# A change to a kernel

A Trainium2 kernel in Tile. Each change is traced through the code before it is run; then its result is given, and at the end why.

## The inputs

From the reference program:

~~~python
kernel_name = 'mk_seq_preln_d2_jaxref_r8_b7c2e4'
~~~

The reference program's inputs, by name, type and shape:

~~~text
L0_attn_x: float32 [8, 1024, 128]
L0_attn_Wq: float32 [256, 128]
L0_attn_Wkv_down: float32 [64, 128]
L0_attn_Wk_up: float32 [256, 64]
L0_attn_Wv_up: float32 [256, 64]
L0_attn_Wo: float32 [128, 256]
L0_ffn_gate_w: float32 [14, 128]
L0_ffn_w1: float32 [14, 128, 256]
L0_ffn_b1: float32 [14, 256]
L0_ffn_w2: float32 [14, 256, 128]
L0_ffn_b2: float32 [14, 128]
L1_attn_Wq: float32 [128, 128]
L1_attn_Wk: float32 [128, 128]
L1_attn_Wv: float32 [128, 128]
L1_attn_Wo: float32 [128, 128]
L1_ffn_router_w: float32 [8, 128]
L1_ffn_W1: float32 [8, 128, 512]
L1_ffn_b1: float32 [8, 512]
L1_ffn_W2: float32 [8, 512, 128]
L1_ffn_b2: float32 [8, 128]
~~~

## The kernel

This version passes the check below. Parts that the changes do not touch are left out, as marked.

~~~python
from contextlib import ExitStack
from types import SimpleNamespace
import concourse.bass as bass
import concourse.tile as tile
from concourse import mybir
from concourse._compat import with_exitstack
F32 = mybir.dt.float32
BF16 = mybir.dt.bfloat16
U32 = mybir.dt.uint32
AF = mybir.ActivationFunctionType
ALU = mybir.AluOpType
AX = mybir.AxisListType
PSUM = bass.MemoryType.PSUM
P = 128
NB = 8
T = 1024
D = 128
CPB = T // P
NCHUNK = NB * CPB
# ... lines 20 to 36 left out
SUB = 64
LOW = 3e38
PAIR = 2
NPAIR = NCHUNK // PAIR
FEPS = 1e-6
E1, F1 = 8, 512
K1 = F1 // P
CAP1 = 1280
STEPS1 = 29
UNIT = 16
BLK = 512
CPK = BLK // P
NBLK = NB * T // BLK
NT1 = NB * T // TW0 + E1 - 1
NT1_MAIN = 36
ROWS1 = E1 * REG0 + TW0
RW1 = 2 * D + 1
L_W1, L_W2, L_B1, L_B2 = 0, F1, F1 + K1 * D, F1 + K1 * D + K1
L_END = L_B2 + D
C_ID, C_CAUS, C_LOW, C_BD, C_HM, C_I14, C_I8, C_SCAN = 0, 128, 264, 392, 536, 540, 554, 562
C_SEL = 192
C_E0 = 626
C_TW = C_E0 + E0
C_J = C_TW + CAP0 // TW0
C_TOK = C_J + NT0
C_END = C_TOK + NCHUNK
@with_exitstack
def tile_two_layers(
    ctx: ExitStack,
    tc: tile.TileContext,
    x, wq, wkd, wku, wvu, wo0, gate, blob0,
    wq1, wkv1, wo1, router, blob1, consts, out,
):
    nc = tc.nc
    keep = ctx.enter_context(tc.tile_pool(name="keep", bufs=1))
    stat = ctx.enter_context(tc.tile_pool(name="stat", bufs=2))
    xs = []
    for b in range(NB):
        xb = keep.tile([P, CPB, D], F32, name=f"x{b}", tag=f"x{b}")
        xs.append(xb)
    for b in range(2):
        nc.sync.dma_start(out=xs[b], in_=x[b].rearrange("(c p) d -> p c d", p=P))
    cst = keep.tile([P, C_END], F32, name="cst")
    nc.scalar.dma_start(out=cst, in_=consts)
    ident = cst[:, C_ID:C_ID + P]
    causal = cst[:, C_CAUS:C_CAUS + SUB]
    below = cst[:, C_LOW:C_LOW + P]
    blockdiag = cst[:, C_BD:C_BD + H1 * VW]
    headmask = cst[:, C_HM:C_HM + 4]
    select = cst[:, C_SEL:C_SEL + 8 * VW]
    scanmask = cst[:, C_SCAN:C_SCAN + NCHUNK]
    ones = keep.tile([P, P], F32, name="ones")
# ... lines 89 to 94 stand in the diff
    def expert_tables(tab, psum, ptag, counts, ne, nt):
        tot = psum.tile([P, ne], F32, name="tot", tag=ptag)
        nc.tensor.matmul(tot, lhsT=ones, rhs=counts, start=True, stop=True)
        per = CAP0 // TW0
        grid = tab.tile([P, ne, per], F32, name="grid")
        nc.vector.tensor_tensor(
            grid, tot.unsqueeze(2).to_broadcast([P, ne, per]),
            cst[:, C_TW:C_TW + per].unsqueeze(1).to_broadcast([P, ne, per]), ALU.is_gt,
        )
        tiles = tab.tile([P, ne], F32, name="tiles")
        nc.vector.tensor_reduce(tiles, grid, AX.X, ALU.add)
        upto = tab.tile([P, ne], F32, name="upto")
        nc.vector.tensor_tensor_scan(upto, ones[:, :ne], tiles, 0.0, ALU.mult, ALU.add)
        base = tab.tile([P, ne], F32, name="base")
        nc.vector.scalar_tensor_tensor(base, upto, float(-TW0), tot, ALU.mult, ALU.add)
        lead = tab.tile([P, ne + 1], F32, name="lead")
        nc.vector.memset(lead[:, ne:], float(ne * REG0))
        nc.vector.tensor_tensor(lead[:, :ne], base, cst[:, C_E0:C_E0 + ne], ALU.add)
        hop = tab.tile([P, ne], F32, name="hop")
        nc.vector.tensor_tensor(hop, lead[:, 1:], lead[:, :ne], ALU.subtract)
        j = cst[:, C_TOK:C_TOK + 1]
        past, hops = (tab.tile([P, ne], F32, name=name) for name in ("past", "hops"))
        nc.vector.tensor_scalar(past, upto, j, None, ALU.is_le)
        nc.vector.tensor_tensor(hops, past, hop, ALU.mult)
        both = tab.tile([P, 2], F32, name="both")
        nc.vector.tensor_reduce(both[:, 0:1], hops, AX.X, ALU.add)
        nc.vector.scalar_tensor_tensor(both[:, 0:1], j, float(TW0), both[:, 0:1], ALU.mult, ALU.add)
        nc.vector.tensor_scalar(both[:, 0:1], both[:, 0:1], lead[:, 0:1], float(ne * REG0), ALU.add, ALU.min)
        nc.vector.tensor_reduce(both[:, 1:2], past, AX.X, ALU.add)
        nc.vector.tensor_scalar(both[:, 1:2], both[:, 1:2], float(ne - 1), None, ALU.min)
        ps = psum.tile([1, 2, P], F32, name="both_t", tag=ptag)
        for i in range(2):
            nc.tensor.transpose(ps[:, i, :], both[:, i:i + 1], ident)
        row_j, exp_j = (tab.tile([1, nt], mybir.dt.int32, name=name) for name in ("row_j", "exp_j"))
        nc.vector.tensor_copy(row_j, ps[:, 0, :nt])
        nc.vector.tensor_copy(exp_j, ps[:, 1, :nt])
        return SimpleNamespace(exp_j=exp_j, row_j=row_j, base=base, tot=tot, upto=upto)
    def looked_up(table, nt, engine, top):
        held = {}
        def value(j):
            if j not in held:
                n = min(6, nt - j)
                _, values = nc.values_load_multi_w_load_instructions(
                    table[0:1, j:j + n], engines=[engine], min_val=0, max_val=top,
                    skip_runtime_bounds_check_because="the table is clamped where it is made",
# ... lines 140 to 157 left out
    with ExitStack() as ph:
        wts = ph.enter_context(tc.tile_pool(name="a_w", bufs=1))
        work = ph.enter_context(tc.tile_pool(name="a_work", bufs=2))
        stat0 = ph.enter_context(tc.tile_pool(name="a_stat", bufs=2))
        sc = ph.enter_context(tc.tile_pool(name="a_sc", bufs=3, space=PSUM))
        big = ph.enter_context(tc.tile_pool(name="a_big", bufs=3, space=PSUM))
# ... lines 164 to 184 left out
        def load_rest():
# ... lines 186 to 190 left out
            pinned(
# ... lines 192 to 195 left out
                in_=nil.unsqueeze(1).to_broadcast([P, E0, TI0 * D]),
# ... lines 197 to 201 left out
            pinned(
                nc.gpsimd.dma_start,
                out=rows_out[NT0_MAIN * TW0:, :].rearrange("(j p i) d -> p j (i d)", p=P, i=TI0),
                in_=nil.unsqueeze(1).to_broadcast([P, NT0 - NT0_MAIN, TI0 * D]),
# ... lines 206 to 208 left out
        def bank(shape=(P, BLK), name="big"):
            return big.tile(list(shape), F32, name=name, tag="big")
        class Norm:
            def __init__(self, b, c0, n, xn, xt):
                self.b, self.c0, self.n, self.xn, self.xt = b, c0, n, xn, xt
                self.off = stat0.tile([P, n], F32, name=f"off{n}", bufs=3)
                self.st = stat0.tile([P, n, 6], F32, name=f"bnst{n}", bufs=2)
            def stats(self, i, n=2):
                for j in range(i, i + n):
                    nc.vector.bn_stats(self.st[:, j, :], xs[self.b][:, self.c0 + j, :])
                for j in range(i, i + n):
                    nc.vector.bn_aggr(mvs[self.b][:, self.c0 + j, :], self.st[:, j, :])
            def power(self):
                cs = slice(self.c0, self.c0 + self.n)
                ve = stat0.tile([P, self.n], F32, name=f"ve{self.n}")
                nc.vector.tensor_scalar(ve, mvs[self.b][:, cs, 1], LN_EPS, None, ALU.add)
                pinned(nc.gpsimd.tensor_tensor, rstds[self.b][:, cs], ve, mhalf[:, :self.n], ALU.pow)
            def offset(self):
                cs = slice(self.c0, self.c0 + self.n)
                nc.vector.scalar_tensor_tensor(
                    self.off, mvs[self.b][:, cs, 0], -1.0, rstds[self.b][:, cs], ALU.mult, ALU.mult
                )
            def scaled(self, i, shared=False):
                for j in (i, i + 1):
                    c = self.c0 + j
# ... lines 234 to 243 left out
            def turned(self, i, n=CPK):
                tp = bank((P, n, P), "tp")
                for j in range(n):
                    nc.tensor.transpose(tp[:, j, :], self.xn[:, self.c0 + i + j, :], ident)
                c = self.c0 + i
                nc.scalar.copy(self.xt[:, c * P:(c + n) * P], tp.rearrange("p c t -> p (c t)"))
        def combined_weights():
            ps = bank((P, 2, 8 * HD0), "lat")
# ... lines 252 to 254 left out
        def values(b, c2):
            ps = bank((P, 2, 8 * HD0), "val")
# ... lines 257 to 264 left out
        def project(n, of_k, h):
# ... lines 266 to 270 left out
            cols = slice(h * BLK, (h + 1) * BLK)
            ps = bank(name="prj")
            nc.tensor.matmul(ps, lhsT=w[:, g * P:(g + 1) * P], rhs=xT[b][:, cols], start=True, stop=True)
            nc.scalar.copy(dst[n][:, cols], ps)
        def largest(n, qc, kb, hp, pools=(big, big)):
# ... lines 276 to 278 left out
            for h, pool in zip((2 * hp, 2 * hp + 1), pools):
                r = slice(32 * h, 32 * h + 32)
                ps = pool.tile([P, BLK], F32, name="big" if pool is big else "st")
                nc.tensor.matmul(
                    ps, lhsT=qTs[n][r, qc * P:(qc + 1) * P], rhs=kTs[n][r, kb * BLK:(kb + 1) * BLK],
# ... lines 284 to 291 left out
        def spread_rows():
            n, qb, nm = spreading.pop(0)
            ps = bank(name="nmt")
# ... lines 295 to 301 left out
            for i in range(3):
                for h in range(4):
                    row = 32 * h + i
                    nc.sync.dma_start(
                        out=nbs[n][row:row + 1, qb * BLK:(qb + 1) * BLK].rearrange("o (c t) -> o c t", c=CPK),
                        in_=parts[i][CPK * h:CPK * (h + 1), :],
                    )
        def scores(n, qb, kc, heads, e):
            cols = slice(qb * BLK, (qb + 1) * BLK)
            for h, pool in heads:
                r = slice(32 * h, 32 * h + 32)
                r3 = slice(32 * h, 32 * h + 3)
                st = pool.tile([P, BLK], F32, name="st" if pool is sc else "big")
# ... lines 315 to 320 left out
        def weigh(n, qb, kc, e, den, half=None):
            b, g = divmod(n, 2)
            key = (n, qb, den)
            if kc == (1 if den else 0):
                vds[key] = pvd.tile([P, BLK], F32, name="den" if den else "num")
            cols = slice(0, BLK) if half is None else slice(half * BLK // 2, (half + 1) * BLK // 2)
            for h in range(4):
                c0 = (4 * g + h) * HD0
                nc.tensor.matmul(
                    vds[key][32 * h:32 * h + 32, cols],
                    lhsT=ones[:, :HD0] if den else vs[b][:, kc, c0:c0 + HD0], rhs=e[:, h, cols],
                    start=kc == (1 if den else 0), stop=kc == CPB - 1 and half != 0,
                )
        def settle(n, qb, pieces):
# ... lines 335 to 338 left out
            s = work.tile([P, BLK], F32, name="dens", bufs=1)
            nc.scalar.copy(s, vds.pop((n, qb, True)))
            w = BLK // pieces
            def divide(i):
                cols = slice(i * w, (i + 1) * w)
                nc.vector.reciprocal(s[:, cols], s[:, cols])
                pinned(
                    nc.gpsimd.tensor_tensor,
                    out_b[:, g, qb * BLK + i * w:qb * BLK + (i + 1) * w], top[:, cols], s[:, cols], ALU.mult,
                )
            return [lambda i=i: divide(i) for i in range(pieces)]
        def numerator(n, qb):
            s = work.tile([P, BLK], F32, name="nums", bufs=1)
            nc.scalar.copy(s, vds.pop((n, qb, False)))
            tops.append(s)
        moving = []
# ... lines 355 to 357 left out
        class Finish:
            def __init__(self, b, c0, n):
                self.b, self.c0, self.n = b, c0, n
                self.shape = [P, n, E0]
                self.flat = "p c e -> p (c e)"
            def project(self, i, n=CPK):
                b, c0 = self.b, self.c0 + i
                ps = bank((P, n, D), "op")
                for j in range(n):
                    c = c0 + j
# ... lines 368 to 372 left out
                xv = xs[b][:, c0:c0 + n, :]
                nc.vector.tensor_tensor(xv, ps, xv, ALU.add)
            def norm(self):
# ... lines 376 to 380 left out
                return Norm(b, self.c0, self.n, self.xn, xT[b])
            def tile(self, name, shape=None, **kw):
                return stat0.tile([P, CPB, *(shape or self.shape)[2:]], F32, name=name, **kw)[:, :self.n]
            def logits(self):
                lg = bank(self.shape, "lg")
                for j in range(self.n):
                    c = self.c0 + j
                    nc.tensor.matmul(
                        lg[:, j, :], lhsT=xT[self.b][:, c * P:(c + 1) * P], rhs=gate_sb, start=True, stop=True
                    )
                mx = self.tile("mx", [P, self.n])
                nc.vector.tensor_reduce(mx, lg, AX.X, ALU.max)
                self.pr = self.tile("pr")
                nc.vector.tensor_tensor(
                    self.pr, lg, mx.unsqueeze(2).to_broadcast(self.shape), ALU.subtract
                )
            def exponentials(self):
                self.ex = self.tile("ex")
                nc.scalar.activation(self.ex, self.pr, AF.Exp)
            def indices(self):
                return cst[:, C_I14:C_I14 + E0].unsqueeze(1).to_broadcast(self.shape)
            def choose(self, k, cand):
                fi = chosen[:, k, self.b, self.c0:self.c0 + self.n]
                nc.vector.tensor_reduce(fi, cand, AX.X, ALU.min)
                oh = self.tile(f"oh{k}_", bufs=2 - k)
                nc.vector.tensor_tensor(oh, cand, fi.unsqueeze(2).to_broadcast(self.shape), ALU.is_equal)
                return oh
            def first(self):
                cand = self.tile("cand")
                nc.vector.scalar_tensor_tensor(cand, self.pr, 0.0, self.indices(), ALU.is_lt, ALU.max)
                self.oh1 = self.choose(0, cand)
            def second(self):
                rest = self.tile("rest", bufs=1)
                nc.vector.scalar_tensor_tensor(rest, self.oh1, -LOW, self.pr, ALU.mult, ALU.add)
# ... lines 415 to 417 left out
            def third(self):
                cand = self.tile("cand")
                nc.vector.tensor_tensor(
                    cand, self.rest, self.top2.unsqueeze(2).to_broadcast(self.shape), ALU.is_lt
# ... lines 422 to 429 left out
            def softmax(self):
                self.p1, self.p2 = (self.tile(name, [P, self.n]) for name in ("p1", "p2"))
                nc.vector.tensor_reduce(self.p1, self.ex, AX.X, ALU.add)
                nc.vector.reciprocal(self.p1, self.p1)
                nc.vector.tensor_tensor(self.p2, self.e2, self.p1, ALU.mult)
            def weights(self):
# ... lines 436 to 439 left out
                for k, p in enumerate((self.p1, self.p2)):
                    nc.vector.tensor_tensor(shares[:, k, self.b, self.c0:self.c0 + self.n], p, s, ALU.mult)
# ... lines 442 to 462 left out
            def rank(self):
                ps = bank([P, E0, self.n], "rk")
# ... lines 465 to 467 left out
                nc.tensor.matmul(
                    ps.rearrange("p e c -> p (e c)"), lhsT=ones, rhs=self.ahead, start=False, stop=True
# ... lines 470 to 475 left out
            def places(self):
                n, b, c0 = self.n, self.b, self.c0
                ats = [stat0.tile([P, CPB], U32, name=f"at{k}") for k in range(2)]
                for k in range(2):
                    mine = ranks[:, k, b, c0:c0 + n]
                    nc.vector.tensor_reduce(mine, self.picks[k], AX.X, ALU.add)
                    to = self.tile("to", [P, n])
                    nc.vector.scalar_tensor_tensor(
                        to, chosen[:, k, b, c0:c0 + n], float(UNIT * REG0), mine, ALU.mult, ALU.add
# ... lines 485 to 487 left out
                def move(j, k):
                    ins = nc.gpsimd.indirect_dma_start(
                        out=rows_in, out_offset=bass.IndirectOffsetOnAxis(ap=ats[k][:, j:j + 1], axis=0),
                        in_=xn[:, c0 + j, :], in_offset=None,
# ... lines 492 to 496 left out
                moving.extend(lambda j=j, k=k: move(j, k) for k in range(2) for j in range(n))
            def choice(self):
                return [
                    self.logits, self.first, self.exponentials, self.second, self.third, self.fourth,
                    self.exponential2, self.count, self.rank, self.places, self.softmax, self.weights,
# ... lines 502 to 513 left out
        norms = [Norm(0, c0, CPK, xn, xT[0]) for c0 in (0, CPK)]
# ... lines 515 to 518 left out
        for f in norms:
            f.offset()
# ... lines 521 to 532 left out
        beside = [norm.offset, lambda: project(0, False, 1), lambda: norm.scaled(0), lambda: norm.scaled(2)]
# ... lines 534 to 541 left out
        for j in range(LEAD):
# ... lines 543 to 547 left out
            if j % 2:
                for _ in range(2):
# ... lines 550 to 556 left out
        def normalised(h0, norm, stats, power, offset, scaled, turned):
# ... lines 558 to 560 left out
            at(h0 + offset, lambda: norm[0].offset())
# ... lines 562 to 609 left out
        for n, qb in blocks:
            for kc in range(CPB):
                for hp in range(2):
                    quiet = h + LEAD >= STEPS
                    if hp == 0:
                        e = work.tile([P, 4, BLK], F32, name="e", bufs=4)
# ... lines 616 to 634 left out
                    for _ in range(2 if quiet else h % 2):
                        if dividing:
                            dividing.pop(0)()
                    if kc % 2 == 1 and hp == 1:
                        for i in range(4):
                            if not quiet:
                                pinned(nc.gpsimd.tensor_tensor, first[:, i, :], first[:, i, :], e[:, i, :], ALU.add)
                            elif h < STEPS - 1:
                                nc.vector.tensor_tensor(first[:, i, :], first[:, i, :], e[:, i, :], ALU.add)
                    if hp == 1:
                        weighing = (n, qb, kc, e)
                        if kc % 2 == 0:
                            first = e
                        else:
                            summing = (n, qb, kc, first)
                    if moving and (quiet or h % 4 == 2):
                        moving.pop(0)()
# ... lines 652 to 659 left out
        weigh(n, qb, CPB - 2, first, den=True)
# ... lines 661 to 664 left out
        s = work.tile([P, BLK], F32, name="dens", bufs=1)
        num, den = (vds.pop((n, qb, d)) for d in (False, True))
        for i in range(CPK + 1):
            if i < CPK:
                cols = slice(i * P, (i + 1) * P)
                nc.vector.reciprocal(s[:, cols], den[:, cols])
                nc.vector.tensor_tensor(
                    outs[NB - 1, 0][:, n % 2, qb * BLK + i * P:qb * BLK + (i + 1) * P], num[:, cols], s[:, cols],
# ... lines 673 to 678 left out
        norm.offset()
# ... lines 680 to 684 left out
        for piece in f.choice():
            piece()
            if piece == f.exponential2:
                nc.scalar.activation(stat0.tile([P, 1], F32, name="unread0"), ones[:, :1], AF.Gelu)
        for piece in moving:
            piece()
    wts1 = ctx.enter_context(tc.tile_pool(name="c_w", bufs=1, side="right"))
# ... lines 692 to 694 left out
    router_sb = wts1.tile([P, E1], F32, name="router_sb")
# ... lines 696 to 698 left out
    restart1 = wts1.tile([P, E1, CPB + 1], F32, name="restart1")
    vas = [wts1.tile([P, PAIR * H1, 2, 16], F32, name=f"va{i}") for i in range(4)]
    nil1 = wts1.tile([P, TI0, RW1], F32, name="nil1")
    counts1 = keep.tile([P, E1], F32, name="counts1")
# ... lines 703 to 707 left out
    def load_layer1():
# ... lines 709 to 711 left out
        nc.sync.dma_start(out=router_sb, in_=router)
# ... lines 713 to 731 left out
    def warm():
        row = wts1.tile([P, D], F32, name="unread")
# ... lines 734 to 741 left out
    def tiles0(ph, first, last):
        work = ph.enter_context(tc.tile_pool(name="b_work", bufs=2, reuse_waits="tile"))
# ... lines 744 to 746 left out
        if first == 0:
# ... lines 748 to 761 left out
        def stage(j):
            e = expert_of(j)
            t = work.tile([P, 1, B_END], F32, name="wt", bufs=4)
            ins = nc.vector.tensor_copy(t, blob[:, bass.ds(e, 1), :]).ins
            if j == 0:
                behind(ins, last_move[0], mybir.DependencyClass.Sync)
            return t[:, 0, :]
# ... lines 769 to 784 left out
        def output0(j, t, w, g):
            ps = py_ps.tile([P, TI0, D], F32, name="py")
# ... lines 787 to 793 left out
            nc.vector.tensor_tensor(
                y, ps, w[:, B_B2:B_B2 + D].unsqueeze(1).to_broadcast([P, TI0, D]), ALU.add
# ... lines 796 to 801 left out
        def places():
            half = NB // 2 * CPB
            shape = [P, half, E0]
            for b in range(0, NB, NB // 2):
                for k in range(2):
                    bs = slice(b, b + NB // 2)
                    pick = work.tile(shape, F32, name="pick", bufs=1)
                    of_expert = chosen[:, k, bs, :].rearrange("p b c -> p (b c)").unsqueeze(2).to_broadcast(shape)
                    yield lambda: nc.vector.tensor_tensor(
                        pick, of_expert, cst[:, C_I14:C_I14 + E0].unsqueeze(1).to_broadcast(shape), ALU.is_equal
                    )
                    yield lambda: nc.vector.tensor_tensor(
                        pick, pick, tables0.base.unsqueeze(1).to_broadcast(shape), ALU.mult
# ... lines 815 to 825 left out
        ):
            placing = places() if first == 0 else iter(())
            made, ahead = [], [fetch(j) for j in range(first, min(first + 4, last))]
            weights = [stage(j) for j in range(first, first + 2)]
            t = ahead.pop(0)
            ready = [(t, turn(t))]
            for j in range(first, last):
                if j + 4 < last:
                    ahead.append(fetch(j + 4))
                if j + 2 < last:
                    weights.append(stage(j + 2))
# ... lines 837 to 863 left out
    pv = keep.tile([P, E1, NCHUNK], F32, name="pv")
    late = ctx.enter_context(tc.tile_pool(name="late", bufs=1))
    blob_1 = late.tile([P, E1, L_END], F32, name="blob_1")
    where1 = late.tile([P, NCHUNK], U32, name="where1")
    with ExitStack() as ph:
        work = ph.enter_context(tc.tile_pool(name="c_work", bufs=2))
        pa = ph.enter_context(tc.tile_pool(name="c_pa", bufs=4, space=PSUM))
        stat1 = ph.enter_context(tc.tile_pool(name="c_stat", bufs=2))
        pk = ph.enter_context(tc.tile_pool(name="c_pk", bufs=1, space=PSUM))
        pm = ph.enter_context(tc.tile_pool(name="c_pm", bufs=3, space=PSUM))
# ... lines 874 to 876 left out
        PPB = CPB // PAIR
        TP = PAIR * P
        gots, accs, norms, xns, xTs, qks, qms, kks, ams = ({} for _ in range(9))
        states, oTs, os_, atts, rows, xT2s = ({} for _ in range(6))
        def at_pair(p):
            b, i = divmod(p, PPB)
            return b, slice(PAIR * i, PAIR * i + PAIR)
        def tokens_of(p):
            b, cs = at_pair(p)
            return rows[b][:, cs, D:2 * D]
        def stats(p):
            x1 = tokens_of(p)
            st = stat1.tile([P, PAIR, 6], F32, name="bnst1")
            mv = stat1.tile([P, PAIR, 2], F32, name="mv1", bufs=6)
# ... lines 891 to 893 left out
            ve = stat1.tile([P, PAIR], F32, name="ve1")
            nc.vector.tensor_scalar(ve, mv[:, :, 1], LN_EPS, None, ALU.add)
            rs = stat1.tile([P, PAIR], F32, name="rs1", bufs=6)
            ins = tc.keep_in_program_order(nc.gpsimd.tensor_tensor(rs, ve, mhalf[:, :PAIR], ALU.pow)).ins
            if gathered[0] == PAIR * NPAIR:
# ... lines 899 to 902 left out
        def offset(p):
            mv, rs = norms[p]
            off = stat1.tile([P, PAIR], F32, name="off", bufs=4)
            nc.vector.scalar_tensor_tensor(off, mv[:, :, 0], -1.0, rs, ALU.mult, ALU.mult)
            norms[p] = off, rs
# ... lines 908 to 920 left out
        def gather(p, i):
            b, cs = at_pair(p)
            if i == 0:
                gots[p] = work.tile([P, PAIR, 2, D], F32, name="got", bufs=3)
            for k in range(2):
                ins = tc.keep_in_program_order(nc.gpsimd.indirect_dma_start(
                    out=gots[p][:, i, k, :], out_offset=None, in_=rows_out,
                    in_offset=bass.IndirectOffsetOnAxis(
                        ap=found[:, b, k, cs.start + i:cs.start + i + 1], axis=0
# ... lines 930 to 932 left out
        def weigh1(p):
            b, cs = at_pair(p)
            if p % PPB == 0:
# ... lines 936 to 940 left out
            for i in range(PAIR):
                c = cs.start + i
                nc.scalar.mul(accs[p][:, i, :], gots[p][:, i, 0, :], shares[:, 0, b, c:c + 1])
        def combine(p, i):
            b, cs = at_pair(p)
            acc, c = accs[p], cs.start + i
# ... lines 947 to 949 left out
            if i == PAIR - 1:
                nc.vector.tensor_scalar(acc, acc, -100.0, 100.0, ALU.max, ALU.min)
                nc.vector.tensor_tensor(tokens_of(p), xs[b][:, cs, :], acc, ALU.add)
        def transposed(dst, src):
            tp = pm.tile([P, PAIR, P], F32, name="tp", tag="pm")
# ... lines 955 to 957 left out
        def front_norm(p):
            xns[p] = xn = work.tile([P, PAIR, D], F32, name="xn")
            normalise(xn, p)
# ... lines 961 to 963 left out
        def front_project(p):
            qks[p] = qk = work.tile([P, 2, TP], F32, name="qk", bufs=4)
            ps = pm.tile([P, 2, TP], F32, name="qk_ps", tag="pm")
# ... lines 967 to 972 left out
        def keys_values(p):
            ps = pm.tile([P, 2, PAIR, D], F32, name="kv_ps", tag="pm")
            xt = xTs.pop(p)
            for i in range(PAIR):
                cols = slice(i * P, (i + 1) * P)
                nc.tensor.matmul(ps[:, 0, i, :], lhsT=xt[:, cols], rhs=wkv_sb[:, D:], start=True, stop=True)
            for i in range(PAIR):
                cols = slice(i * P, (i + 1) * P)
                nc.tensor.transpose(ps[:, 1, i, :], qks[p][:, 1, cols], ident)
            kks[p] = kk = work.tile([P, PAIR, D], F32, name="kk", bufs=3)
            for s in range(2):
                r = slice(SUB * s, SUB * s + SUB)
                nc.scalar.copy(
                    vas[p % 4][r, :, s, :HD1], ps[r, 0].rearrange("p c (h m) -> p (c h) m", h=H1)
                )
            nc.scalar.copy(kk, ps[:, 1])
# ... lines 989 to 991 left out
        def advance(p, i, s):
            if p % PPB == 0 and i == 0 and s == 0:
                states[p, 0, 0] = no_state
                sums[0] = pk.tile([P, H1 * VW], F32, name="sums")
            if p % PPB == PPB - 1 and i == PAIR - 1 and s == 1:
                return
            r = slice(SUB * s, SUB * s + SUB)
            nc.tensor.matmul(
                sums[0].rearrange("p (h m) -> p h m", h=H1), lhsT=kks[p][r, i, :], rhs=vas[p % 4][r, H1 * i:H1 * i + H1, s, :VW],
                start=p % PPB == 0 and i == 0 and s == 0, stop=True, skip_group_check=True,
# ... lines 1002 to 1006 left out
        def scores1(p):
            ams[p] = am = work.tile([P, 4, PAIR, 4, SUB], F32, name="am")
            shape = [P, PAIR * 4, SUB]
            flat = "p c h t -> p (c h) t"
            ps = [pa.tile([P, PAIR, 4, SUB], F32, name="a") for g in range(4)]
            for g in range(2):
                nc.tensor.matmul(
                    ps[g].rearrange(flat), lhsT=low.rearrange("t s j -> t (s j)"),
                    rhs=later.unsqueeze(1).to_broadcast([SUB, PAIR * 4, SUB]), start=True, stop=True,
                )
            for i in range(PAIR):
                for rows_s, s in halves():
                    cols = slice(i * P + SUB * s, i * P + SUB * s + SUB)
                    for g in range(4):
                        r = slice(32 * g, 32 * g + 32)
                        nc.tensor.matmul(
                            ps[g][rows_s, i], lhsT=qks[p][r, 1, cols], rhs=qms[p][r, :, cols],
                            start=g >= 2, stop=True, skip_group_check=g < 2,
                        )
            for g in range(4):
                if g >= 2:
                    nc.vector.tensor_tensor(
                        am[:, g].rearrange(flat), ps[g].rearrange(flat),
                        causal.unsqueeze(1).to_broadcast(shape), ALU.mult,
                    )
                else:
                    nc.scalar.activation(am[:, g].rearrange(flat), ps[g].rearrange(flat), AF.Relu)
        def within(p):
            oT = pm.tile([P, PAIR, 2, 2, SUB], F32, name="oT", tag="pm")
# ... lines 1036 to 1048 left out
        def turned(p):
            os_[p] = o = pm.tile([P, PAIR, 2, 4, 2, VW], F32, name="o", tag="pm")
            oT = oTs.pop(p)
            for i in range(PAIR):
                for _, s in halves():
# ... lines 1054 to 1058 left out
                            start=i == 0 and s == 0, stop=False, skip_group_check=True,
                        )
                for hi in range(2):
                    nc.tensor.matmul(
                        o[:, i, hi].rearrange("p g s m -> p (g s m)"), lhsT=oT[:, i, hi, :],
                        rhs=select, start=False, stop=True, skip_group_check=True,
                    )
        def divide(p):
            o = os_.pop(p)
            z = work.tile([P, PAIR * H1], F32, name="z")
            nc.vector.tensor_scalar(z, o.rearrange("p c r g s m -> p (c r g s) m")[:, :, HD1], FEPS, None, ALU.add)
            nc.vector.reciprocal(z, z)
            atts[p] = att = work.tile([P, PAIR, 2, 8, HD1], F32, name="att")
            for i in range(PAIR):
                nc.vector.tensor_tensor(
                    att[:, i].rearrange("p s r m -> p r s m"),
                    o[:, i].rearrange("p r g s m -> p (r g) s m")[:, :, :, :HD1],
                    z[:, H1 * i:H1 * i + H1].rearrange("p (r s) -> p r s", s=2).unsqueeze(3).to_broadcast(
                        [P, 8, 2, HD1]
                    ),
                    ALU.mult,
                )
        def att_transposed(p):
            att = atts[p]
            tp = pm.tile([P, PAIR, P], F32, name="tp", tag="pm")
            for i in range(PAIR):
                nc.tensor.transpose(tp[:, i, :], att[:, i].rearrange("p s r m -> p (s r m)"), ident)
            atts[p] = work.tile([P, PAIR, 2, SUB], F32, name="attT")
            nc.scalar.copy(atts[p], tp.rearrange("p c (l t) -> p c l t", l=2))
        def project_out(p):
            attT = atts.pop(p)
            py = pm.tile([P, PAIR, D], F32, name="py", tag="pm")
            for i in range(PAIR):
                for lo in range(2):
                    for r, s in halves():
                        nc.tensor.matmul(
                            py[r, i, :], lhsT=attT[r, i, lo, :], rhs=wo_sb[r, lo, :],
                            start=lo == 0, stop=lo == 1,
                        )
            nc.vector.tensor_tensor(tokens_of(p), py, tokens_of(p), ALU.add)
        def back_norm(p):
            b, cs = at_pair(p)
            if p % PPB == 0:
                xT2s[b] = work.tile([P, T], F32, name="xT2", bufs=1)
            normalise(rows[b][:, cs, :D], p)
# ... lines 1104 to 1110 stand in the diff
                self.shape = [P, n, E1]
# ... lines 1112 to 1123 stand in the diff
                nc.vector.tensor_tensor(
# ... lines 1125 to 1131 stand in the diff
                nc.vector.tensor_reduce(self.top, self.ex, AX.X, ALU.add)
                nc.vector.reciprocal(self.top, self.top)
            def choose(self):
                cand = self.tile("cand1")
                nc.vector.scalar_tensor_tensor(
                    cand, self.pr, 0.0, cst[:, C_I8:C_I8 + E1].unsqueeze(1).to_broadcast(self.shape),
                    ALU.is_lt, ALU.max,
                )
                self.which = self.tile("which", [P, self.n])
                nc.vector.tensor_reduce(self.which, cand, AX.X, ALU.min)
                self.oh = self.tile("oh")
                nc.vector.tensor_tensor(
                    self.oh, cand, self.which.unsqueeze(2).to_broadcast(self.shape), ALU.is_equal
                )
            def count(self):
                n = self.n
                mine, ahead = (stat1.tile([P, E1, CPB + 1], F32, name=name, bufs=1) for name in ("mine", "ahead1"))
                if n < CPB:
                    nc.vector.memset(mine, 0.0)
                nc.vector.tensor_copy(mine[:, :, 0], counts1)
                nc.vector.tensor_copy(mine[:, :, 1:n + 1].rearrange("p e c -> p c e"), self.oh)
                flat = "p e c -> p (e c)"
                nc.vector.tensor_tensor_scan(
                    ahead.rearrange(flat), restart1.rearrange(flat), mine.rearrange(flat), 0.0, ALU.mult, ALU.add
                )
                nc.vector.tensor_copy(counts1, ahead[:, :, CPB])
                self.mine, self.ahead = mine[:, :, 1:n + 1], ahead[:, :, :n]
            def rank(self):
                ps = pm.tile([P, E1, self.n], F32, name="rk", tag="pm")
                flat = "p e c -> p (e c)"
                nc.tensor.matmul(ps.rearrange(flat), lhsT=below, rhs=self.mine, start=True, stop=False)
                nc.tensor.matmul(ps.rearrange(flat), lhsT=ones, rhs=self.ahead, start=False, stop=True)
                self.pick = self.tile("cand1")
                nc.vector.tensor_tensor(self.pick, ps.rearrange("p e c -> p c e"), self.oh, ALU.mult)
            def places(self):
                b, c0, n = self.b, self.c0, self.n
                to = self.tile("to1", [P, n])
                nc.vector.tensor_reduce(to, self.pick, AX.X, ALU.add)
                nc.vector.scalar_tensor_tensor(to, self.which, float(UNIT * REG0), to, ALU.mult, ALU.add)
                cs = slice(b * CPB + c0, b * CPB + c0 + n)
                nc.vector.tensor_scalar(where1[:, cs], to, float(TW0), None, ALU.add)
                moving.extend(lambda c=c: move(rows[b], where1[:, b * CPB:(b + 1) * CPB], c) for c in range(c0, c0 + n))
            def keep_top(self):
                c0 = self.b * CPB + self.c0
                nc.vector.tensor_tensor(
                    pv[:, :, c0:c0 + self.n].rearrange("p e c -> p c e"), self.oh,
                    self.top.unsqueeze(2).to_broadcast(self.shape), ALU.mult,
                )
        moves = set()
        def move(row, at, c):
            ins = nc.gpsimd.indirect_dma_start(
                out=rows1, out_offset=bass.IndirectOffsetOnAxis(ap=at[:, c:c + 1], axis=0),
                in_=row[:, c, :], in_offset=None,
            ).ins
            tc.declare_no_dep(ins, group="rows1", reason="rows are distinct")
            tc.add_to_no_dep_group("rows1", ins)
            moves.add(ins.name)
            last = next(
                i for i in reversed(nc.cur_bb.bb.instructions) if i.engine == ins.engine and i.name not in moves
            )
            behind(ins, last.name)
            since.append(ins.name)
        def gather_to(n):
            for h in range(gathered[0], min(n, PAIR * NPAIR)):
                gather(*divmod(h, PAIR))
            gathered[0] = max(n, gathered[0])
        def stage(p, f, *args):
            if 0 <= p < NPAIR:
                f(p, *args)
        def scatter(n):
            for _ in range(n):
                if moving:
                    moving.pop(0)()
        def combined(p):
            weigh1(p)
            combine(p, 0)
            combine(p, 1)
            stats(p)
        slots = {}
        def planned(t, r, plan):
            pieces = (
                r.logits, r.choose, r.exponentials, r.count, r.softmax, r.rank, r.places, r.keep_top,
            )
            for f, (n, slot) in zip(pieces, plan):
                slots.setdefault((t + n, slot), []).append(f)
        for b in range(NB - 2):
            planned(PPB * b + PPB + 2, Route(b, 0, CPB), (
                (0, 2), (1, 0), (1, 0), (2, 0), (2, 0), (3, 0), (3, 1), (3, 1),
            ))
        planned(NPAIR - 2, Route(NB - 2, 0, CPB), (
            (0, 2), (0, 2), (0, 2), (1, -1), (1, -1), (1, 0), (1, 1), (1, 2),
        ))
# ... lines 1224 to 1230 stand in the diff
        front_norm(0)
        front_transposed(0)
# ... lines 1233 to 1251 stand in the diff
            pieces(t, -1)
            gather_to(12 + 2 * t if t > 2 else (10, 13, 16)[t])
            scattered = 1 if 12 + 2 * t < PAIR * NPAIR else 2
            scatter(scattered)
            stage(t + 2, front_transposed)
            stage(t - 2, att_transposed)
            stage(t + 3, combine, 1)
            stage(t, advance, 0, 0)
            stage(t + 3, stats)
            gather_to(13 + 2 * t if t > 2 else (11, 14, 17)[t])
            scatter(scattered)
            stage(t - 3, back_norm)
            pieces(t, 0)
            stage(t + 1, front_project)
            stage(t, advance, 0, 1)
            pieces(t, 1)
            stage(t - 1, turned)
            stage(t - 1, divide)
            stage(t + 3, offset)
            stage(t - 3, back_transposed)
            stage(t - 2, project_out)
            stage(t, advance, 1, 0)
# ... lines 1274 to 1279 stand in the diff
                    store_nil(e)
            elif t < E1 // 2 + E1:
                e = t - E1 // 2
                nc.scalar.dma_start(out=blob_1[:, e, :], in_=blob1[:, e, :])
        assert not slots
        p = NPAIR - 1
        within(p)
        att_transposed(p - 1)
        offset(p - 2)
        back_norm(p - 2)
        scatter(3)
        turned(p)
        divide(p)
        project_out(p - 1)
        back_transposed(p - 2)
        stats(p - 1)
        att_transposed(p)
        project_out(p)
        stats(p)
        offset(p - 1)
        back_norm(p - 1)
        first, second = (Route(NB - 1, c0, CPB // 2) for c0 in (0, CPB // 2))
        first.logits()
        first.choose()
        first.exponentials()
        offset(p)
        back_norm(p)
        back_transposed(p - 1)
# ... lines 1308 to 1317 stand in the diff
        second.count()
        second.rank()
        second.places()
        scatter(4)
        second.softmax()
        assert not moving
        second.keep_top()
    out_rows = out.rearrange("b t d -> (b t) d")
    with ExitStack() as ph:
        tab = ph.enter_context(tc.tile_pool(name="d_tab", bufs=1, reuse_waits="tile"))
        over = tab.tile([1, 1], mybir.dt.int32, name="over")
        tables = SimpleNamespace()
        def tiles1(main, first, last):
            work = main.enter_context(tc.tile_pool(name="d_work", bufs=2, reuse_waits="tile"))
            px = main.enter_context(tc.tile_pool(name="d_px", bufs=2, space=PSUM, reuse_waits="tile"))
            ph_ps = main.enter_context(tc.tile_pool(name="d_ph", bufs=4, space=PSUM, reuse_waits="tile"))
            py_ps = main.enter_context(tc.tile_pool(name="d_py", bufs=2, space=PSUM, reuse_waits="tile"))
            if first == 0:
                with tc.manual_schedule(engines={mybir.EngineType.PE, mybir.EngineType.DVE}):
                    tables.__dict__.update(expert_tables(tab, px, "px", counts1, E1, NT1).__dict__)
                    most = tab.tile([1, 1], F32, name="most")
                    nc.vector.tensor_reduce(most, tables.tot[0:1, 1:], AX.X, ALU.max)
                    more = tab.tile([1, 1], F32, name="more")
                    nc.vector.tensor_scalar(more, tables.upto[0:1, E1 - 1:], float(-NT1_MAIN), 0.0, ALU.add, ALU.max)
                    nc.vector.scalar_tensor_tensor(over, most, float(-CAP1), more, ALU.add, ALU.max)
            row_of1 = looked_up(tables.row_j, NT1, mybir.EngineType.SP, E1 * REG0)
            expert_of1 = looked_up(tables.exp_j, NT1, mybir.EngineType.DVE, E1 - 1)
            def fetch1(j):
                r = row_of1(j)
                t = work.tile([P, TI0, RW1], F32, name="xr", bufs=6)
                nc.sync.dma_start(
                    out=t.rearrange("p i d -> p (i d)"),
                    in_=rows1[bass.ds(r, TW0), :].rearrange("(p i) d -> p (i d)", i=TI0),
                )
                return t
            def stage1(j):
                e = expert_of1(j)
                t = work.tile([P, 1, L_END], F32, name="wt", bufs=3)
                nc.vector.tensor_copy(t, blob_1[:, bass.ds(e, 1), :])
                return t[:, 0, :]
            def turn1(t):
                ps = px.tile([P, TI0, P], F32, name="px")
                for i in range(TI0):
                    nc.tensor.transpose(ps[:, i, :], t[:, i, :D], ident)
                xt = work.tile([P, TW0], F32, name="xt", bufs=3)
# ... lines 1363 to 1373 left out
            def output1(t, w, g):
                ps = py_ps.tile([P, TI0, D], F32, name="py")
# ... lines 1376 to 1384 left out
                nc.vector.tensor_tensor(
                    y, ps, w[:, L_B2:L_B2 + D].unsqueeze(1).to_broadcast([P, TI0, D]), ALU.add
# ... lines 1387 to 1397 left out
            ):
                made, ahead = [], [fetch1(j) for j in range(first, min(first + 4, last))]
                t = ahead.pop(0)
                ready = [(t, stage1(first), turn1(t))]
                for j in range(first, last):
# ... lines 1403 to 1418 left out
        with tc.If(crowd > 0):
            with ExitStack() as main:
                tiles1(main, NT1_MAIN, NT1)
            dropped(tc, nc, SimpleNamespace(
                pv=pv, ones=ones, below=below, scanmask=scanmask, ident=ident, blob_1=blob_1,
# ... lines 1424 to 1426 left out
def dropped(ph, tc, nc, v):
    res = ph.enter_context(tc.tile_pool(name="e_res", bufs=1))
    work = ph.enter_context(tc.tile_pool(name="e_work", bufs=2))
    psum = ph.enter_context(tc.tile_pool(name="e_ps", bufs=2, space=PSUM))
    ones, pv = v.ones, v.pv
    full = [P, E1, NCHUNK]
    thr = res.tile([P, E1], F32, name="thr")
    nc.vector.memset(thr, 0.0)
    cmp = res.tile(full, F32, name="cmp")
    def wide(t):
        return t.unsqueeze(2).to_broadcast(full)
    def count(t):
        n = work.tile([P, E1], F32, name="n")
        nc.vector.tensor_reduce(n, t, AX.X, ALU.add)
        ps = psum.tile([P, E1], F32, name="pc", tag="pc")
        nc.tensor.matmul(ps, lhsT=ones, rhs=n, start=True, stop=True)
        return ps
    for i in range(STEPS1):
        bit = 0.5 ** i
        cand = work.tile([P, E1], F32, name="candidate")
        nc.vector.tensor_scalar(cand, thr, bit, None, ALU.add)
        nc.vector.tensor_tensor(cmp, pv, wide(cand), ALU.is_ge)
        up = work.tile([P, E1], F32, name="up")
        nc.vector.tensor_scalar(up, count(cmp), float(CAP1), bit, ALU.is_ge, ALU.mult)
        nc.vector.tensor_tensor(thr, thr, up, ALU.add)
    above = res.tile(full, F32, name="above")
    nc.vector.tensor_tensor(above, pv, wide(thr), ALU.is_gt)
    room = work.tile([P, E1], F32, name="room")
    nc.vector.tensor_scalar(room, count(above), -1.0, float(CAP1), ALU.mult, ALU.add)
    at = res.tile(full, F32, name="at")
    nc.vector.tensor_tensor(at, pv, wide(thr), ALU.is_equal)
    flat = "p e c -> p (e c)"
    before = psum.tile(full, F32, name="pc", tag="pc")
    nc.tensor.matmul(before.rearrange(flat), lhsT=v.below, rhs=at.rearrange(flat), start=True, stop=True)
    total = psum.tile(full, F32, name="pc", tag="pc")
    nc.tensor.matmul(total.rearrange(flat), lhsT=ones, rhs=at.rearrange(flat), start=True, stop=True)
    nc.vector.tensor_copy(cmp, v.scanmask.unsqueeze(1).to_broadcast(full))
# ... lines 1464 to 1481 left out
    for blk in range(NBLK):
# ... lines 1483 to 1492 left out
        xt = work.tile([P, BLK], F32, name="xt")
        nc.vector.tensor_copy(xt, tp.rearrange("p c t -> p (c t)"))
        g = work.tile([P, K1, BLK], F32, name="g")
        for k in range(K1):
            ps = psum.tile([P, BLK], F32, name="ph")
            nc.tensor.matmul(ps, lhsT=w[:, L_W1 + k * P:L_W1 + (k + 1) * P], rhs=xt, start=True, stop=True)
            nc.scalar.activation(g[:, k, :], ps, AF.Relu, bias=w[:, L_B1 + k:L_B1 + k + 1])
        py = psum.tile([P, CPK, D], F32, name="py")
# ... lines 1501 to 1507 left out
        nc.vector.tensor_tensor(
            y, py, w[:, L_B2:L_B2 + D].unsqueeze(1).to_broadcast([P, CPK, D]), ALU.add
# ... lines 1510 to 1517 left out
def _constants(np):
# ... lines 1519 to 1530 left out
    c[:, C_I8:C_I8 + E1] = np.arange(E1) / UNIT
# ... lines 1532 to 1537 left out
def kernel(**inputs):
# ... lines 1539 to 1542 left out
    given = {
# ... lines 1544 to 1571 left out
        "blob1": np.concatenate(
            [
                a["L1_ffn_W1"].transpose(1, 0, 2),
                a["L1_ffn_W2"].reshape(E1, K1, P, D).transpose(2, 0, 1, 3).reshape(P, E1, K1 * D),
                a["L1_ffn_b1"].reshape(E1, K1, P).transpose(2, 0, 1),
                np.broadcast_to(a["L1_ffn_b2"], (P, E1, D)),
# ... lines 1578 to 1584 left out
    for name, v in given.items():
        v = np.ascontiguousarray(v)
        arrays[f"in_{name}"] = v
        args.append(nc.dram_tensor(f"in_{name}", v.shape, mybir.dt.from_np(v.dtype), kind="ExternalInput").ap())
    args.append(nc.dram_tensor("out_x", (NB, T, D), F32, kind="ExternalOutput").ap())
# ... lines 1590 to 1593 left out
~~~

## The check

Each version is built for the chip and then run in the instruction-level simulator with its race detector on. The run must end, and the outputs must be finite and agree with the reference within bounds. A version can fail by a data race, a semaphore race, a deadlock, NaN or inf, wrong values, a read of memory that it has not written, or a refusal by the build. The simulator fills memory that was never written with NaN and refuses most reads of bytes that still belong to an earlier tile. Tile gives a tile its slot at its first write; tiles of one tag take their slots in the order in which the code first writes them, while other ready work may be reordered; a deadlock over slots is found when the kernel is built.

## Change 1, to the kernel above

~~~diff
--- before.py
+++ after.py
@@ -89,6 +89,13 @@
     nc.gpsimd.memset(ones, 1.0)
     mhalf = keep.tile([P, CPB], F32, name="mhalf")
     nc.gpsimd.memset(mhalf, -0.5)
+    ones_b = ones.bitcast(BF16)
+    def keep_busy(bank, n):
+        for _ in range(n):
+            nc.tensor.matmul(
+                bank.rearrange("p (a b) -> p a b", a=2), lhsT=ones_b[:, :P],
+                rhs=ones_b.unsqueeze(1).to_broadcast([P, 2, 2 * P]), start=True, stop=True,
+            )
     xT = [None] * NB
     mvs = [keep.tile([P, CPB, 2], F32, name=f"mv{b}", tag=f"mv{b}") for b in range(NB)]
     rstds = [keep.tile([P, CPB], F32, name=f"rs{b}", tag=f"rs{b}") for b in range(NB)]
@@ -1104,7 +1111,18 @@
         def back_transposed(p):
             b, cs = at_pair(p)
             transposed(xT2s[b][:, cs.start * P:cs.stop * P], rows[b][:, cs, :D])
-        moving = []
+        moving, lgs = [], {}
+        def pair_logits(p):
+            b, cs = at_pair(p)
+            if p % PPB == 0:
+                lgs[b] = stat1.tile([P, CPB, E1], F32, name="lgs", bufs=1)
+            lg = pm.tile([P, PAIR, E1], F32, name="lg", tag="pm")
+            for i in range(PAIR):
+                c = cs.start + i
+                nc.tensor.matmul(
+                    lg[:, i, :], lhsT=xT2s[b][:, c * P:(c + 1) * P], rhs=router_sb, start=True, stop=True
+                )
+            nc.vector.tensor_copy(lgs[b][:, cs, :], lg)
         class Route:
             def __init__(self, b, c0, n):
                 self.b, self.c0, self.n = b, c0, n
@@ -1112,12 +1130,15 @@
             def tile(self, name, shape=None):
                 return stat1.tile([P, CPB, *(shape or self.shape)[2:]], F32, name=name, bufs=1)[:, :self.n]
             def logits(self):
-                lg = pm.tile(self.shape, F32, name="lg", tag="pm")
-                for j in range(self.n):
-                    c = self.c0 + j
-                    nc.tensor.matmul(
-                        lg[:, j, :], lhsT=xT2s[self.b][:, c * P:(c + 1) * P], rhs=router_sb, start=True, stop=True
-                    )
+                if self.b in lgs:
+                    lg = lgs[self.b]
+                else:
+                    lg = pm.tile(self.shape, F32, name="lg", tag="pm")
+                    for j in range(self.n):
+                        c = self.c0 + j
+                        nc.tensor.matmul(
+                            lg[:, j, :], lhsT=xT2s[self.b][:, c * P:(c + 1) * P], rhs=router_sb, start=True, stop=True
+                        )
                 mx = self.tile("mx1", [P, self.n])
                 nc.vector.tensor_reduce(mx, lg, AX.X, ALU.max)
                 self.pr = self.tile("pr1")
@@ -1125,7 +1146,7 @@
                     self.pr, lg, mx.unsqueeze(2).to_broadcast(self.shape), ALU.subtract
                 )
             def exponentials(self):
-                self.ex = self.tile("ex1")
+                self.ex = self.pr
                 nc.scalar.activation(self.ex, self.pr, AF.Exp)
             def softmax(self):
                 self.top = self.tile("top", [P, self.n])
@@ -1224,7 +1245,8 @@
         def pieces(t, slot):
             for f in slots.pop((t, slot), ()):
                 f()
-        gather_to(4)
+        keep_busy(pm.tile([P, BLK], F32, name="unread", tag="pm"), 44)
+        gather_to(3)
         combined(0)
         gather_to(6)
         offset(0)
@@ -1233,19 +1255,23 @@
         combined(1)
         gather_to(8)
         front_project(0)
+        offset(1)
+        front_norm(1)
+        keys_values(0)
         combined(2)
         gather_to(9)
-        offset(1)
-        front_norm(1)
+        scores1(0)
         front_transposed(1)
         offset(2)
         store_nil(E1)
         for t in range(NPAIR):
             stage(t + 3, weigh1)
-            stage(t, keys_values)
+            if t:
+                stage(t, keys_values)
             stage(t + 2, front_norm)
             stage(t + 3, combine, 0)
-            stage(t, scores1)
+            if t:
+                stage(t, scores1)
             stage(t - 1, advance, 1, 1)
             stage(t - 1, within)
             stage(t - 3, offset)
@@ -1274,6 +1300,8 @@
             if t == NPAIR - 1:
                 scatter(5)
             stage(t - 2, stats)
+            if t - 3 < NPAIR - PPB:
+                stage(t - 3, pair_logits)
             pieces(t, 2)
             if t < E1 // 2:
                 for e in range(2 * t, 2 * t + 2):
@@ -1308,10 +1336,10 @@
         first.count()
         back_transposed(p)
         first.rank()
+        first.softmax()
         second.logits()
         first.places()
         scatter(4)
-        first.softmax()
         first.keep_top()
         second.choose()
         second.exponentials()
~~~

### Trace

1. The hunks, in order.
- After the `mhalf` memset: `ones_b`, a BF16 view of `ones`, and `keep_busy(bank, n)`.
- New `pair_logits(p)`: PSUM tile `lg` (tag `pm`), SBUF tile `lgs` (pool `stat1`, `bufs=1`), dict `lgs`.
- `Route.logits` reads `lgs[self.b]` if present, else keeps the old matmuls.
- `exponentials`: `self.ex = self.pr`, so Exp runs in place; tag `ex1` disappears.
- Prologue: one `pm` tile with 44 matmuls; `gather_to(4)` becomes `gather_to(3)`; `offset(1)`, `front_norm(1)`, `keys_values(0)` and `scores1(0)` come earlier, with `if t:` guards in the loop.
- Loop: `stage(t - 3, pair_logits)` while `t - 3 < NPAIR - PPB`.
- Tail: `first.softmax()` moves ahead of `second.logits()`.

2. Operands of `keep_busy`. `ones` is [128, 128] F32, 512 bytes per partition, so the BF16 view is [128, 256]. `lhsT=ones_b[:, :P]` is [128, 128]. `rhs` is broadcast to [128, 2, 256], which is 512 moving columns. `bank` is [128, 512] F32, viewed as [128, 2, 256], exactly 2 KiB. The Trainium skill's PSUM page limits a matmul output to one bank of 512 fp32, and this fits with F32 output. Both operands are in SBUF and both are BF16.

3. Are those bytes written and finite? `nc.gpsimd.memset(ones, 1.0)` covers every byte. 1.0 in F32 is 0x3F800000, so the halves are 0 and 1.0 in BF16; all sums are finite. Each matmul has `start=True, stop=True`, so nothing accumulates over old data. The memset of `ones` precedes the matmuls in the program and Tile orders the two.

4. Does the unread tile hold a bank for ever? Its only accessors are 44 TensorE writes, and the release depends on those alone. The next tile that takes this `pm` slot follows them. No bank is added: `pa` 4, `pk` 1 and `pm` 3 make 8.

5. Gathers. `gather_to(3)` issues h = 0, 1, 2: pair 0 complete and half of pair 1. `combined(0)` reads `gots[0][:, i, 0, :]` for i = 0, 1, written by h = 0, 1. `gather_to(6)` adds 3, 4, 5, so pair 1 (h = 2, 3) is complete before `combined(1)`, and pair 2 (4, 5) before `combined(2)`. `gots` has `bufs=3`: h = 6 opens pair 3 in pair 0's slot after `combined(0)`, and h = 8 opens pair 4 in pair 1's slot after `combined(1)`. The Pool chain is gathers 0..2, pow(0), gathers 3..5, pow(1), 6..7, pow(2), 8. Each pow needs only gathers in front of it, so no cycle appears.

6. The moved prologue stages. `offset(1)` reads `norms[1]`, set by `stats(1)` within `combined(1)`, which precedes it. `front_norm(1)` follows `offset(1)`. It takes the second of the default two `xn` slots; `xn` of pair 2 comes at t = 0, after `front_transposed(0)` used pair 0's. `keys_values(0)` needs `xTs[0]` (from `front_transposed(0)`) and `qks[0]` (from `front_project(0)`), both earlier.

7. Does `scores1(0)` find `qms[0]`? The line that sets `qms` is left out, in `front_project` or in the end of `keys_values`; both are traced before `scores1(0)`. Its four `pa` tiles fill the four slots and are read by its own ScalarE and VectorE lines. At t = 0 the guards skip both stages, so neither runs twice; at t = 1 `keys_values(1)` follows `front_project(1)` of t = 0. `advance(0, 0, 0)` at t = 0 reads `kks[0]` and `vas[0]`, already made. This also closes.

8. `pair_logits` by hand. At t = 3, p = 0: `lgs[0]` is created, and matmuls for c = 0, 1 read `xT2s[0]` columns 0..255. `stage(t - 3, back_transposed)` in the same trip wrote those columns earlier. VectorE copies [128, 2, 8] F32 out of PSUM into `lgs[0][:, 0:2, :]`. At t = 6, p = 3 fills c = 6, 7, and then `pieces(6, 2)` runs `Route(0).logits`, planned at 4·0 + 4 + 2 = 6 in slot 2. All eight chunks are there.

9. Middle and last trips. For b = 3, pairs 12..15 run at t = 15..18 and logits at t = 18, slot 2. For b = 6, pairs 24..27 run at t = 27..30; logits come at `NPAIR - 2` = 30, slot 2, after p = 27. At t = 31, p = 28 is not below 28, so `lgs` never gets 7 and the two routes of batch 7 take the old matmuls from `xT2s[7]`, whose transposes are all traced before the uses (`second.logits` reads chunks 4..7 after `back_transposed(31)`).

10. Can `lgs` with `bufs=1` be overwritten early? `lgs[b+1]` is first written at t = 4b + 7, while both readers of `lgs[b]`, the max and the subtract, are traced at t = 4b + 6. Tile's release of the old tile waits for them. The `lg` bank receives two `start=True` outputs on disjoint columns. The second clears only bits, and neither accumulates.

11. In-place Exp: does `choose` see raw differences? It tests `self.pr, 0.0 ... is_lt`, which would fail on exponentials. The plan puts both at (1, 0), appended choose first; for batch 6 both are at (0, 2) in the same order; in the tail `choose()` precedes `exponentials()` twice. The write-after-read on one tile is tracked by Tile. `logits`, the only other user of `pr`, is finished by then.

12. `pr1` now lives until softmax, with one slot. For b ≤ 5, softmax is at 4b + 8 and the next `pr1` write at 4b + 10. For batch 6, softmax is at t = 31, slot -1, before the tail. In the tail, `second.logits()` would take `first`'s slot; the moved `first.softmax()` reads `first.ex` before it. `top` is written by `first.softmax`, read by `first.keep_top`, and only then written by `second.softmax`. Without the move the old order would read a tile that lost its slot; the diff includes it.

13. Space: `lgs` adds 8·8·4 = 256 bytes per partition and `ex1` leaves with 256. Net growth is nil.

14. Weighing. No step leaves a fault. The riskiest new access is the softmax read of the aliased `pr1` after another route's logits, closed by `first.softmax()` preceding `second.logits()`. Next is the `lgs` index range, closed by `t - 3 < NPAIR - PPB` together with `if self.b in lgs`. What remains open is only how the builder treats the BF16 view. The forecast is that the version passes.

Verdict before the run: it passes the check (chance of passing: 88 in 100).

### Result

The version passed the check. It also gave the right result on a Trainium2 chip.

## Why change 1 passed

A near version deadlocked:

~~~text
DeadlockException: Deadlock detected!
Tile pr1_22834 (needed by I-22835, InstTensorTensor from kernel.py::1145) is waiting for a slot of tag 'pr1' (without tag= or offset=, a tile's tag is its name) of pool 'c_stat' (bufs=1); all of that tag's slots are held by pr1_22794.
If the tiles on a line above must be live at the same time, raise bufs= for their tag or give some of them another tag.
  line 1618, in kernel: with tile.TileContext(nc) as tc:
~~~

From that version to this one:

~~~diff
--- before.py
+++ after.py
@@ -1337,8 +1337,8 @@
         back_transposed(p)
         first.rank()
+        first.softmax()
         second.logits()
         first.places()
         scatter(4)
-        first.softmax()
         first.keep_top()
         second.choose()
~~~

The riskiest edit is `self.ex = self.pr`. Before it, `pr1` was last read by `choose` and Exp; now it also stays live until `nc.vector.tensor_reduce(self.top, self.ex, AX.X, ALU.add)` in `softmax`. `Route.tile` gives every such tile `bufs=1`, so two routes cannot hold a `pr1` at once.

Inside the loop each route's softmax is planned before the next route's logits. In the tail two routes of batch `NB - 1` interleave, and there `first.softmax()` now stands before `second.logits()`. The first tile's last reader is thus traced before the second tile's first write.

The near version differs only in leaving `first.softmax()` after `scatter(4)`. Its message says that `pr1_22834`, needed by an InstTensorTensor, waits for a slot of tag `pr1` held by `pr1_22794`. Line 1145 is the `nc.vector.tensor_tensor(` of the subtract in `Route.logits`. Only the tail of the near version puts one route's logits before another's softmax, so these are the subtract of `second.logits()` and the tile of `first`: the softmax that would free the slot comes later on the same VectorE stream. The rule, one slot for a tag whose tiles are given `bufs=1`, held until the last access, comes from the message and from Tile's slot allocation.

`choose` still reads raw differences, since each plan and the tail put it before `exponentials`.

The trace in hindsight. The forecast was right; step 12 decided it, by placing `first.softmax()` before `second.logits()`. Step 12 is false in "the old order would read a tile that lost its slot": Tile does not hand over a slot with a reader outstanding, and the near version's build stopped with a deadlock on `pr1`. Its trips recount correctly: softmax at 4b + 8, next `pr1` write at 4b + 10. Step 13's 256 bytes against 256 also recounts. Step 7 rested on left-out lines for `qms`, and step 6 partly for `xTs`; the pass settles both for the simulator. The pass and the chip result also settle step 14's doubt about the BF16 view.

To carry over. When a change aliases one tile to another whose tag has `bufs=1`, find the alias's last reader and check that it is traced before the next first write of that tag, especially where a tail interleaves two users.
